# A change to a kernel

A Trainium2 kernel in raw Bass for eight cores. Each change is traced through the code before it is run; then its result is given, and at the end why.

## The inputs

The reference program's inputs, by name, type and shape, before any split over the cores:

~~~text
L0_attn_x: float32 [8, 512, 256]
L0_attn_norm_w: float32 [256]
L0_attn_norm_b: float32 [256]
L0_attn_in_w: float32 [256, 1024]
L0_attn_in_b: float32 [1024]
L0_attn_conv_w: float32 [512, 4]
L0_attn_conv_b: float32 [512]
L0_attn_bc_w: float32 [512, 32]
L0_attn_bc_b: float32 [32]
L0_attn_dtr_w: float32 [512, 16]
L0_attn_dtr_b: float32 [16]
L0_attn_dt_w: float32 [16, 512]
L0_attn_dt_b: float32 [512]
L0_attn_out_w: float32 [512, 256]
L0_attn_out_b: float32 [256]
L0_ffn_wqkv: float32 [2, 256, 1536]
L0_ffn_q_scale: float32 [2, 64]
L0_ffn_k_scale: float32 [2, 64]
L0_ffn_wo: float32 [2, 512, 256]
L0_ffn_ln_g: float32 [2, 256]
L0_ffn_ln_b: float32 [2, 256]
L0_ffn_w1: float32 [2, 256, 1364]
L0_ffn_b1: float32 [2, 1364]
L0_ffn_w2: float32 [2, 682, 256]
L0_ffn_b2: float32 [2, 256]
L1_attn_Wq: float32 [256, 1024]
L1_attn_Wk: float32 [256, 1024]
L1_attn_Wv: float32 [256, 1024]
L1_attn_Wf: float32 [256, 1024]
L1_attn_Wb: float32 [256, 16]
L1_attn_A_log: float32 [16]
L1_attn_dt_bias: float32 [1024]
L1_attn_Wg: float32 [256, 1024]
L1_attn_bg: float32 [1024]
L1_attn_Wo: float32 [1024, 256]
L1_attn_norm_w: float32 [64]
L1_ffn_W1: float32 [1024, 256]
L1_ffn_W2: float32 [256, 1024]
L1_ffn_ln_g: float32 [256]
L1_ffn_ln_b: float32 [256]
L1_ffn_router_W: float32 [128, 256]
L1_ffn_router_b: float32 [128]
L1_ffn_raw_U: float32 [128, 256]
L1_ffn_raw_V: float32 [128, 256]
L1_ffn_gamma: float32 [1, 1, 256]
~~~

## The kernel

This version passes the check below. Parts that the changes do not touch are left out, as marked.

~~~python
from contextlib import ExitStack
import numpy as np
import concourse.bass as bass
from concourse import mybir
F32 = mybir.dt.float32
BF16 = mybir.dt.bfloat16
ACT = mybir.ActivationFunctionType
ALU = mybir.AluOpType
AX = mybir.AxisListType.X
P = 128
CORES = 8
B, L, H = 1, 512, 256
NT = L // P
HC = H // P
# ... lines 15 to 17 left out
DEPTH, NH, DH, WIN = 2, 8, 64, 128
FI = NH * DH
FC = FI // P
HID = int(H * 4 * 2 / 3)
UC = -(-HID // P)
# ... lines 23 to 47 left out
    after = (i[None, :] > i[:, None]).astype(np.float32)
# ... lines 49 to 60 left out
class Banks:
# ... lines 62 to 64 left out
        for i, (key, engine) in enumerate(products):
# ... lines 66 to 72 left out
    def claim(self, pe, key):
        before = self.place[key] - len(self.banks)
        if before >= 0:
            pe.wait_ge(self.emptied_sem[self.by[before]], self.nth[before])
        return self.bank(key)
    def filled(self, eng, key):
        eng.wait_ge(self.filled_sem, self.place[key] + 1)
        return self.bank(key)
    def emptied(self, eng, key):
        i = self.place[key]
        eng.wait_ge(self.emptied_sem[self.by[i]], self.nth[i])
class Memory:
# ... lines 85 to 99 left out
    def over(self, homes, name, shape, dt=F32):
        for before, after in zip(homes, homes[1:]):
            assert self.home[before][1] == self.home[after][0], homes
# ... lines 103 to 144 left out
def block_products():
# ... lines 146 to 150 left out
    for g, (l, t) in enumerate(ATT):
# ... lines 152 to 163 left out
        out += [(("nT",) + ATT[g - 1], "act")] if g else []
        out += [(("wo", l, t), "dve")]
    out += hidden(1, 2) + [(("down", 1, 2), "dve"), (("nT", 1, 3), "act")] + hidden(1, 3) + [(("out", 1), "dve"), (("down", 1, 3), "dve")]
# ... lines 167 to 172 left out
def stage_one(nc, ctx, block, ps, mem, w, consts):
# ... lines 174 to 183 left out
    wo = [sb(f"wo{l}", [P, FC, H]) for l in range(DEPTH)]
    w1 = [sb(f"w1_{l}", [P, HC, 2 * HID]) for l in range(DEPTH)]
    w2 = [sb(f"w2_{l}", [P, UC, H]) for l in range(DEPTH)]
    out_w = sb("out_w", [P, IC, H])
# ... lines 188 to 201 left out
    zero_row = zeros[0:1, :]
    xf = sb("xf", [P, NT, H])
    xs = sb("xs", [P, NT, H])
# ... lines 205 to 216 left out
    nT = hid[:, NH * 2 * P + UC * P:].rearrange("p (c t) -> p c t", c=HC)
# ... lines 218 to 253 left out
    FB = Banks(block_products(), [ps[:, i, :] for i in range(FFN_BANKS)], sem("blk_filled"),
               {"act": sem("blk_act_emptied"), "dve": sem("blk_dve_emptied")})
# ... lines 256 to 260 left out
    shifted = [[sem(f"shifted_{l}_{t}") for t in range(NT)] for l in range(DEPTH)]
# ... lines 262 to 309 left out
    loads = {"x": [(xs[:], x_rows[0])], "ident": [(ident, const("ident"))]}
    for l in range(DEPTH):
        loads[f"qkv{l}"] = [(wqkv[l][:], wide(w["L0_ffn_wqkv"][l]))]
        loads[f"wo{l}"] = [(wo[l][:], wide(w["L0_ffn_wo"][l]))]
        loads[f"ffn{l}"] = [
            (w1[l][:], wide(w["L0_ffn_w1"][l])),
            (w2[l][:, 0:UC - 1], wide(w["L0_ffn_w2"][l, 0:(UC - 1) * P])),
            (w2[l][0:LAST, UC - 1], w["L0_ffn_w2"][l, (UC - 1) * P:HID]),
            (w2[l][LAST:LAST + 1, UC - 1], w["L0_ffn_b2"][l:l + 1]),
            (cols["ln_g"][:, l * HC:(l + 1) * HC], w["L0_ffn_ln_g"][l].rearrange("(c p) -> p c", p=P)),
            (cols["ln_b"][:, l * HC:(l + 1) * HC], w["L0_ffn_ln_b"][l].rearrange("(c p) -> p c", p=P)),
        ]
        for part in range(2):
            at, b1 = (2 * l + part) * UC, w["L0_ffn_b1"][l, part * HID:(part + 1) * HID]
            loads[f"ffn{l}"] += [
                (cols["b1"][:, at:at + UC - 1], b1[0:(UC - 1) * P].rearrange("(c p) -> p c", p=P)),
                (cols["b1"][0:LAST, at + UC - 1:at + UC], b1[(UC - 1) * P:HID].unsqueeze(1)),
            ]
    loads["window"] = [(window_table, const("window"))]
    loads["rope"] = [(rope_table, const("rope")), (scales[:, 0], w["L0_ffn_q_scale"].partition_broadcast(P)),
                     (scales[:, 1], w["L0_ffn_k_scale"].partition_broadcast(P))]
    loads["ssm_in"] = [(in_w[:], wide(w["L0_attn_in_w"])), columns("norm_w"), columns("norm_b"), columns("in_b")]
    loads["conv"] = [(conv_w[:], w["L0_attn_conv_w"].rearrange("(c p) k -> p c k", p=P)), columns("conv_b")]
    loads["ssm_rates"] = [
        (bcr_w[:, :, 0:NS], wide(w["L0_attn_bc_w"][:, 0:NS])),
        (bcr_w[:, :, 32:32 + NS], wide(w["L0_attn_bc_w"][:, NS:2 * NS])),
        (bcr_w[:, :, 64:64 + DTR], wide(w["L0_attn_dtr_w"])),
        (dt_w[:], w["L0_attn_dt_w"]), columns("dt_b"),
        (small_b[0:NS, :], w["L0_attn_bc_b"][0:NS].unsqueeze(1)),
        (small_b[32:32 + NS, :], w["L0_attn_bc_b"][NS:2 * NS].unsqueeze(1)),
        (small_b[64:64 + DTR, :], w["L0_attn_dtr_b"].unsqueeze(1)),
    ]
    loads["ssm_out"] = [(out_w[:], wide(w["L0_attn_out_w"])), (w2[1][LAST + 1:LAST + 2, UC - 1], w["L0_attn_out_b"].unsqueeze(0))]
    ORDER = ("x", "ident", "ssm_in", "conv", "qkv0", "rope", "window", "ssm_rates", "wo0", "ffn0", "qkv1", "wo1", "ffn1",
             "ssm_out")
    assert set(ORDER) == set(loads)
    loaded = {group: sem("loaded_" + group) for group in ORDER}
    def loads_done(eng, *groups):
        for group in groups:
            eng.wait_ge(loaded[group], 16 * len(loads[group]))
    def load_row(sp, n):
        if n >= 2:
            sp.wait_ge(bx_ready, 2 * (n - 1))
        sp.dma_start(brow[:, n % 2, :], rows_b[n].partition_broadcast(P)).then_inc(b_loaded[n % 2], 16)
    def rows_free(sp, point):
        j = HALF_AT.get(point)
        if j is not None and j % 2 and (j + 7) // 2 < NS:
            load_row(sp, (j + 7) // 2)
    def load_next(sp, group):
        for dst, src in later.loads[group]:
            sp.dma_start(dst, src).then_inc(later.loaded[group], 16)
    def out_bank(t):
        return (FB.bank(("out", 1)) if t // 2 else CB.bank(("out", 0)))[:, t % 2 * H:(t % 2 + 1) * H]
    @block.sync
    def _(sp):
        with nc.allow_non_contiguous_dma(reason="per-feature vectors as columns, once"):
            for group in ORDER:
                for dst, src in loads[group]:
                    sp.dma_start(dst, src).then_inc(loaded[group], 16)
            sp.wait_ge(memset_done, 1)
            for g, (l, t) in enumerate(ATT):
                if g == 0:
                    MB.emptied(sp, ("mean",))
                    sp.dma_start(rows_b, bcr[:, 0, :]).then_inc(b_stored, 16)
                    sp.wait_ge(b_stored, 16)
                    load_row(sp, 0)
                    load_row(sp, 1)
                if g == 1:
                    load_row(sp, 2)
                    load_row(sp, 3)
                if g == 3:
                    FB.filled(sp, ("v", 0, NT - 1))
                    MB.filled(sp, ("dt", IC - 1))
                    load_next(sp, "queries")
                if g == 6:
                    FB.filled(sp, ("down", 0, NT - 1))
                    load_next(sp, "setup")
                    load_next(sp, "hidden")
                if g == 7:
                    FB.filled(sp, ("v", 1, NT - 1))
                    load_next(sp, "keys")
# ... lines 391 to 401 stand in the diff
            for i in range(2):
                FB.filled(sp, ("nT", 1, NT - 2 + i))
                sp.dma_start(xs[:, NT - 2 + i], x_rows[0][:, NT - 2 + i]).then_inc(x_again[1 + i], 16)
            FB.filled(sp, ("h", 1, NT - 1, HIDDEN_BANKS - 1))
            load_next(sp, "down")
    @block.tensor
    def _(pe):
        def mm(out, lhsT, rhs, first, last):
            return pe.matmul(out, lhsT, rhs, start=first, stop=last)
        def close(product, banks):
            product.then_inc(banks.filled_sem, 1)
        def turn(banks, key, source, n):
            bank = banks.claim(pe, key)
            for i in range(n):
                last = pe.transpose(bank[:, i * P:(i + 1) * P], source(i), ident)
            close(last, banks)
        def ssm_inputs():
            pe.wait_ge(opening["zn"], NT)
            for c in range(HC):
                turn(MB, ("zT", c), lambda t: zs[:, t, c * P:(c + 1) * P], NT)
            MB.emptied(pe, ("zT", HC - 1))
            loads_done(pe, "ssm_in")
            ssm_project("xb", 0)
        def ssm_project(name, first_chunk, chunks=range(IC)):
            for f in chunks:
                bank = MB.claim(pe, (name, f))
                at = (first_chunk + f) * P
                for c in range(HC):
                    last = mm(bank, in_w[:, c, at:at + P], zT[:, c, :], c == 0, c == HC - 1)
                close(last, MB)
        def ssm_rows():
            pe.wait_ge(xa_ready, IC)
            loads_done(pe, "ssm_rates")
            bank = FB.claim(pe, ("BCR",))
            for c in range(IC):
                last = mm(bank[0:64 + DTR, :], bcr_w[:, c, :], xa[:, c, :], c == 0, c == IC - 1)
            close(last, FB)
        def ssm_rates():
            pe.wait_ge(steps_ready, 1)
            for c in range(IC):
                bank = MB.claim(pe, ("dt", c))
                close(mm(bank, dt_w[:, c * P:(c + 1) * P], bcr[:, 2, :], True, True), MB)
        def ssm_mean():
            bank = MB.claim(pe, ("mean",))
            pe.wait_ge(dt_ready, IC)
            for c in range(IC):
                last = mm(bank[0:NS, :], mean_w[:], dt[:, c, :], c == 0, c == IC - 1)
            close(last, MB)
        def ssm_row(point):
            j = HALF_AT.get(point)
            if j is None or j % 2 == 0 and j or j == HALVES - 1:
                return
            n = (j + 1) // 2
            if n == 0:
                pe.wait_ge(c_split, 1)
            bank = CB.claim(pe, ("Crow", n))
            close(mm(bank, pick3[:, n:n + 1].to_broadcast([64 + NS, P]), bc3[:, 0, :], True, True), CB)
        def features(l, t):
            if l:
                FB.emptied(pe, ("down", l - 1, t))
            else:
                pe.wait_ge(opening["xn"], t + 1)
            rows = xf if l else xs
            turn(FB, ("hT", l, t), lambda c: rows[:, t, c * P:(c + 1) * P], HC)
        def project(l, t, names):
            FB.emptied(pe, ("hT", l, t))
            if t == 0:
                loads_done(pe, f"qkv{l}")
            for name in names:
                i = "qkv".index(name)
                bank = FB.claim(pe, (name, l, t))
                for c in range(HC):
                    last = mm(bank, hT[:, c * L + t * P:c * L + (t + 1) * P], wqkv[l][:, c, i * FI:(i + 1) * FI],
                              c == 0, c == HC - 1)
                close(last, FB)
        def turn_qk(l, t):
            g = l * NT + t
            for i, name in enumerate(("qT", "kT")):
                pe.wait_ge(qk_ready, g + 1)
                turn(FB, (name, l, t), lambda p: qk[:, i, p * P:(p + 1) * P], PAIRS)
        def scores(l, t):
            g = l * NT + t
# ... lines 484 to 530 left out
        def attend_out(l, t):
            bank = FB.claim(pe, ("wo", l, t))
            FB.emptied(pe, ("oT", l, t))
            if t == 0:
                loads_done(pe, f"wo{l}")
            for c in range(FC):
                last = mm(bank[:, 0:H], oT[:, c, :], wo[l][:, c, :], c == 0, c == FC - 1)
# ... lines 538 to 541 left out
        def ffn_in(l, t):
            pe.wait_ge(n_ready, l * NT + t + 1)
            turn(FB, ("nT", l, t), lambda c: xs[:, t, c * P:(c + 1) * P], HC)
        def ffn_hidden(l, t):
            if t == 0:
                loads_done(pe, f"ffn{l}")
            FB.emptied(pe, ("nT", l, t))
            for b in range(HIDDEN_BANKS):
                bank = FB.claim(pe, ("h", l, t, b)).rearrange("p (s i t) -> p s i t", s=2, i=2)
                for i in range(2):
                    f = 2 * b + i
                    m = P if f < UC - 1 else LAST
                    for side, at in enumerate((HID, 0)):
                        for c in range(HC):
                            last = mm(bank[0:m, side, i, :], w1[l][:, c, at + f * P:at + f * P + m], nT[:, c, :],
                                      c == 0, c == HC - 1)
                close(last, FB)
        def ffn_down(l, t):
            bank = FB.claim(pe, ("down", l, t))
            for f in range(UC):
# ... lines 562 to 564 left out
                last = mm(bank[:, 0:H], u[0:m, f, :], w2[l][0:m, f, :], f == 0, f == UC - 1)
# ... lines 566 to 627 left out
    def _(act):
# ... lines 629 to 693 left out
                i = n * IC + c
                if i == 0:
                    act.wait_ge(dt_ready, IC)
                    MB.emptied(act, ("mean",))
                if i >= 2:
                    act.wait_ge(scanned, i - 1)
                run(decay[:, i % 2, :], dt[:, c, :], ACT.Exp, scale=-(n + 1.0)).then_inc(decay_ready, 1)
        def decays(point):
            j = HALF_AT.get(point)
            if j is None:
                return
            if j == 0:
                write_decays(0)
            if j + 1 < HALVES:
                write_decays(j + 1)
        def features(l, t):
            src = FB.filled(act, ("hT", l, t))[:, 0:HC * P]
            free(run(hT_write[:, :, t * P:(t + 1) * P], split3(src, HC), ACT.Copy), FB)
        def square(l, t, i):
            g = l * NT + t
            bank = FB.filled(act, ("qk"[i], l, t))
            if g:
                act.wait_ge(rotated, g)
            run(sq[:, i, :], bank, ACT.Square).then_inc(sq_ready, 1)
        def values(l, t):
            free(run(vv[:, (l * NT + t) % 3, :], FB.filled(act, ("v", l, t)), ACT.Copy), FB)
        def turned_qk(l, t):
            for key, dst in ((("qT", l, t), qT[:]), (("kT", l, t), kT[:, (l * NT + t) % 2])):
                free(run(dst, split3(FB.filled(act, key), PAIRS), ACT.Copy), FB)
        def attention(l, t):
            g = l * NT + t
            lo = 0 if t else P
            def exps(p):
                act.wait_ge(smax_ready, g * PAIRS + p + 1)
                bank = split3(FB.filled(act, ("s", l, t, p)), 2)
                if g:
                    FB.filled(act, ("pT",) + ATT[g - 1] + (p,))
                for h in range(2):
                    last = run(sm[:, p, h, lo:2 * P], bank[:, h, lo:], ACT.Exp, bias=nmax[:, p, h:h + 1],
                               accum_out=rsum[:, p, h:h + 1])
                free(last, FB)
            def take(p):
                src = FB.filled(act, ("pT", l, t, p)).rearrange("p (h k q) -> p h k q", h=2, k=2)
                k = 0 if t else 1
                first, last = score_heads(p)
                free(run(pT[:, first:last + 1:2, k:2, :], src[:, :, k:2, :], ACT.Copy), FB)
            ahead = ATT[g + 1] if g + 1 < TILES else None
            if ahead and ahead[0]:
                features(*ahead)
            for p in range(PAIRS):
                exps(p)
            if ahead:
                square(*ahead, 0)
            take(0)
            take(1)
            if g == 0:
                rates()
            if ahead:
                values(*ahead)
            decays((l, t, "A"))
            take(2)
            if g:
                inverse_deviation(*ATT[g - 1])
            if ahead:
                square(*ahead, 1)
            take(3)
            widen_sums(g)
            decays((l, t, "B"))
            if behind(g):
                ffn_gates(*behind(g))
            tables.hold(ACT.Exp)
            if ahead:
                inverse_norms(g + 1)
            src = FB.filled(act, ("rb", l, t))
            if g:
                FB.filled(act, ("wo",) + ATT[g - 1])
            free(run(oT[:], split3(src, FC), ACT.Copy), FB)
            decays((l, t, "C"))
            if ahead:
                turned_qk(*ahead)
# ... lines 774 to 779 stand in the diff
                pairs = rsum[:, 2 * a:2 * a + 2, :].rearrange("p b i -> p i b")
                dst = rwide[:, 2 * a * P:2 * (a + 1) * P].rearrange("p (i b d) -> p i b d", i=2, b=2)
                last = run(dst, pairs.unsqueeze(3).to_broadcast([P, 2, 2, DH]), ACT.Copy)
            last.then_inc(rwide_ready, 1)
        def stage_two_norms():
            later.loads_done(act, "queries", "setup")
            run(later.squares, later.ubasis[:], ACT.Square, accum_out=later.unit[:, 0:1]).then_inc(later.prep["squares"], 1)
            act.wait_ge(later.prep["squares"], 1)
            run(later.squares, later.vbasis[:], ACT.Square, accum_out=later.unit[:, 1:2]).then_inc(later.prep["squares"], 1)
            run(later.rate[:], later.rate[:], ACT.Exp).then_inc(later.prep["rate_exp"], 1)
        def stage_two_decays(heads):
            act.wait_ge(later.prep["rates"], 1)
            for h in heads:
                last = run(later.decay_s[:, h, :], later.const("gap"), ACT.Exp, scale=later.rate[:, h:h + 1])
            last.then_inc(later.prep["decays"], 1)
        def stage_two_steps():
            rate = later.rate
            for j in range(LH // 2):
                run(later.decay_q[:, j, :], later.const("steps"), ACT.Exp, scale=rate[:, LH + j:LH + j + 1])
            run(later.decay_k[:], rate[:, 0:LH], ACT.Exp, scale=later.const("tail"))
            run(later.decay_all[:], rate[:, LH:], ACT.Exp, scale=float(P))
        def ffn_features(l, t):
            if t == 0:
                loads_done(act, f"ffn{l}")
            src = FB.filled(act, ("nT", l, t))
            for c in range(HC):
                at = l * HC + c
                last = run(nT[:, c, :], src[:, c * P:(c + 1) * P], ACT.Identity,
                           scale=cols["ln_g"][:, at:at + 1], bias=cols["ln_b"][:, at:at + 1])
            free(last, FB)
        def ffn_gates(l, t):
            g = l * NT + t
            tables.hold(ACT.Gelu)
            if g:
                FB.emptied(act, ("h",) + ATT[g - 1] + (HIDDEN_BANKS - 1,))
            for f in range(UC):
                m = P if f < UC - 1 else LAST
                at = (2 * l + 1) * UC + f
                src = FB.filled(act, ("h", l, t, f // 2)).rearrange("p (s i t) -> p s i t", s=2, i=2)
                run(gl[0:m, f, :], src[0:m, 0, f % 2, :], ACT.Gelu, bias=cols["b1"][0:m, at:at + 1]).then_inc(gelu_ready, 1)
        tables.hold(ACT.Exp)
        act.wait_ge(memset_done, 1)
        inverse_root(rstd[:], var[:], opening["var"], 1, rstd_ready)
        for t in range(NT):
            features(0, t)
        inverse_root(rstd[:], var[:], opening["var"], 2, rstd_ready)
        ssm_inputs()
        square(0, 0, 0)
        square(0, 0, 1)
        values(0, 0)
        conv_silus()
        inverse_norms(0)
        ssm_rows()
        gate_silus()
        tables.hold(ACT.Exp)
        turned_qk(0, 0)
        for l, t in ATT:
            attention(l, t)
        stage_two_norms()
        ffn_gates(1, 2)
        tables.hold(ACT.Exp)
        decays(("tail", 0))
        inverse_deviation(1, 3)
        ffn_features(1, 3)
        decays(("tail", 1))
        stage_two_decays(range(LH - UC))
        ffn_gates(1, 3)
        tables.hold(ACT.Exp)
        stage_two_steps()
        FB.emptied(act, ("h", 1, NT - 1, HIDDEN_BANKS - 1))
        stage_two_decays(range(LH - UC, LH))
    @block.vector
    def _(dve):
        chain = Chain(dve, dve_chain)
        norms = [0]
        def tt(out, a, b, op):
            return nc.vector.tensor_tensor(out, a, b, op)
        def norm_statistics(src, tiles, step, ready):
            cut = slice(tiles[0], tiles[-1] + 1)
            for t in tiles:
# ... lines 860 to 976 left out
        def attention(l, t):
# ... lines 978 to 1014 left out
            add_rows(("wo", l, t), t)
# ... lines 1016 to 1033 left out
        def add_rows(key, t):
            if key == ("wo", 0, 0):
                dve.wait_ge(xf_ready, 1)
            tt(xf[:, t, :], xf[:, t, :], FB.filled(dve, key)[:, 0:H], ALU.add)\
                .then_inc(FB.emptied_sem["dve"], 1)
        def norm_starts(l, t):
            dve.wait_ge(shifted[l][t], 16 * 3)
            norm_statistics(xs, [t], chain, var_ready)
        def norm_ends(l, t):
            dve.wait_ge(rstd_ready, 3 + l * NT + t)
            norm_rows(xs, xs, [t], n_ready)
# ... lines 1045 to 1069 left out
        opening_norm(xs, xs, opening["xn"], 1)
        loads_done(dve, "ident")
        dve.wait_ge(opening["xn"], NT)
        opening_norm(xs, zs, opening["zn"], 2)
# ... lines 1074 to 1102 left out
    def _(pool):
# ... lines 1104 to 1162 left out
        def add_x(i, tiles, key):
            pool.wait_ge(x_again[i], 16)
            FB.emptied(pool, key)
            nc.gpsimd.tensor_tensor(xf[:, tiles], xf[:, tiles], xs[:, tiles], ALU.add).then_inc(x_added, 1)
        pool.wait_ge(opening["xn"], NT)
        nc.gpsimd.tensor_copy(xf[:], xs[:]).then_inc(xf_ready, 1)
# ... lines 1169 to 1182 left out
        add_x(2, slice(3, 4), ("wo", 1, 3))
# ... lines 1184 to 1186 left out
    def add_last(dve, t):
# ... lines 1188 to 1192 left out
        added = nc.vector.tensor_tensor(xf[:, t, :], xf[:, t, :], out_bank(t), ALU.add)
# ... lines 1194 to 1201 left out
    before = Tensors()
    before.banks = [CB.bank(("Crow", NS - 1)), decay[:, 0, :], decay[:, 1, :], FB.bank(("h", 1, NT - 1, 2)),
                    FB.bank(("h", 1, NT - 1, 1)), CB.bank(("out", 0)), FB.bank(("down", 1, NT - 1)), FB.bank(("out", 1))]
    before.ident, before.xf, before.add_last, before.tables = ident, xf, add_last, tables
    before.last_down, before.biases = later_steps["down"], later_steps["biases"]
    return before, later
# ... lines 1208 to 1213 left out
def mixer_products():
# ... lines 1215 to 1221 left out
    out += [(("q", f), "act") for f in range(KC)] + [(("uT",), "act")] + [(("nT", c), "act") for c in range(HC)]
# ... lines 1223 to 1239 left out
def stage_two_state(nc, ctx, mem, w, consts):
# ... lines 1241 to 1246 left out
    s.wq, s.router, s.ubasis, s.vbasis, s.uT = over(
        ["wqkv0"], ("wq", [P, HC, KD]), ("router", [P, HC, NB]), ("ubasis", [P, H]), ("vbasis", [P, H]), ("uT", [P, HC, NB]))
# ... lines 1249 to 1257 left out
    s.gamma, s.qd = over(["bcr_w", "dt_w", "turned", "rest"], ("gamma", [P, H]), ("qd", [P, KC, P]))
# ... lines 1259 to 1263 left out
    s.wo, = over(["vv", "qT"], ("wo", [P, KC, H]))
    s.w2t, s.beta, s.top, s.mass, s.kn, s.stat, s.mv, s.var, s.rstd = over(
        ["w1_1"], ("w2t", [P, FFC, H]), ("beta", [P, NT, LH]), ("top", [P, NT, TOPK]),
        ("mass", [P, 4, NT]), ("kn", [P, NT, LH]), ("stat", [P, NT, 6]), ("mv", [P, NT, 2]), ("var", [P, NT]),
        ("rstd", [P, NT]))
    s.xn, = over(["xs"], ("xn", [P, NT, H]))
    s.zn, = over(["hT"], ("zn", [P, NT, H]))
    s.xT, = over(["brow"], ("xT", [P, HC, L]))
    s.nT, = over(["qk"], ("nT", [P, HC, L]))
# ... lines 1273 to 1291 left out
    s.loads = {
# ... lines 1293 to 1303 left out
        "values_gates": [(s.wv1[:], wide("L1_attn_Wv")[:, 1]), (s.wg[:], wide("L1_attn_Wg")),
                         (s.wo[:], wide("L1_attn_Wo"))],
# ... lines 1306 to 1313 left out
    s.prep = {step: sem("prep_" + step) for step in ("squares", "rate_exp", "rates", "unit_max", "unit_roots", "decays",
                                                     "decays_masked", "biases", "basis", "wo")}
# ... lines 1316 to 1323 left out
def stage_two(nc, ctx, block, ps, before, s, result):
    ident, xi, tables = before.ident, before.xf, before.tables
    wq, wk, wf, wg, wb, wo, w1t, w2t, router = s.wq, s.wk, s.wf, s.wg, s.wb, s.wo, s.w1t, s.w2t, s.router
# ... lines 1327 to 1329 left out
    xn, zn, xT, nT, qT, big, beta, r = s.xn, s.zn, s.xT, s.nT, s.qT, s.big, s.beta, s.r
# ... lines 1331 to 1335 left out
    hzT = nT[:, 0, :]
# ... lines 1337 to 1341 left out
    BK = Banks(mixer_products(), before.banks, sem("filled"),
# ... lines 1343 to 1379 left out
    def _(pe):
# ... lines 1381 to 1401 left out
        def routing():
            BK.emptied(pe, ("nT", HC - 1))
            bank = BK.claim(pe, ("r",))
            for t in range(NT):
                at = slice(t * P, (t + 1) * P)
                for c in range(HC):
                    last = mm(bank[:, at], nT[:, c, at], router[:, c, :], c == 0, c == HC - 1)
# ... lines 1409 to 1479 left out
        def result_hidden(t):
            at = slice(t * P, (t + 1) * P)
            bank = BK.claim(pe, ("y", t))[:, 0:H]
# ... lines 1483 to 1485 left out
        def result_mixed(t):
            bank = BK.bank(("y", t))[:, 0:H]
            for i in range(2):
                BK.emptied(pe, ("ss", t, i))
                for c in range(4 * i, 4 * i + 4):
                    last = mm(bank, oT[:, c, :], wo[:, c, :], False, c == KC - 1)
# ... lines 1492 to 1500 left out
        before.last_down()
# ... lines 1502 to 1513 left out
        for c in range(HC):
            turn(("nT", c), lambda t: zn[:, t, c * P:(c + 1) * P], NT)
# ... lines 1516 to 1540 left out
        pe.wait_ge(s.prep["wo"], 1)
# ... lines 1542 to 1554 left out
    def _(act):
# ... lines 1556 to 1600 left out
        for c in range(HC):
            take(nT[:, c, :], ("nT", c), ACT.Identity, scale=col[:, c:c + 1], bias=col[:, HC + c:HC + c + 1])
# ... lines 1603 to 1633 left out
    def _(dve):
# ... lines 1635 to 1688 left out
        def add_result(t):
            tt(xi[:, t, :], xi[:, t, :], BK.filled(dve, ("y", t))[:, 0:H], ALU.add)\
# ... lines 1691 to 1711 left out
        for t in range(NT):
            before.add_last(dve, t)
# ... lines 1714 to 1717 left out
        before.biases()
# ... lines 1719 to 1728 left out
        nc.vector.tensor_scalar(wo[:], wo[:], col[:, 2 * HC:2 * HC + 1], None, ALU.mult).then_inc(s.prep["wo"], 1)
# ... lines 1730 to 1820 left out
def kernel(**inputs):
# ... lines 1822 to 1838 left out
    result = nc.dram_tensor("result", (B, L, H), F32, kind="ExternalOutput").ap()
# ... lines 1840 to 1843 left out
~~~

## The check

Each version is built for the chip and then run in the instruction-level simulator with its race detector on. The run must end, and the outputs must be finite and agree with the reference within bounds. A version can fail by a data race, a semaphore race, a deadlock, NaN or inf, wrong values, a read of memory that it has not written, or a refusal by the build. The simulator fills memory that was never written with NaN and refuses most reads of bytes that still belong to an earlier tile. The race detector takes semaphore waits and drains, with what follows from them, as order. Queue order serves between TensorE's matmuls and transposes, except in the row-tile case below; on another engine it does not order a compute instruction's write after an earlier compute instruction's read, whatever the distance. It also counts as data races, when nothing orders them, two engines on one PSUM bank and 32-partition quadrant, reads included; two matmuls from different row tiles of one tiling mode into one bank and quadrant; and two Pool instructions in which different Q7 cores both read or both write the same 16 partitions, the cores being counted from each operand's start partition. A wait on an engine's compute instruction covers its earlier compute instructions. Most reads of SBUF or PSUM bytes last written under another tensor's name are refused, padding included.

## Change 1, to the kernel above

~~~diff
--- before.py
+++ after.py
@@ -391,11 +391,6 @@
                     FB.emptied(sp, ("k", 1, NT - 1))
                     load_next(sp, "decay_gates")
                     sp.dma_start(xs[:, 0:2], x_rows[0][:, 0:2]).then_inc(x_again[0], 16)
-                FB.emptied(sp, ("wo", l, t))
-                sp.dma_start(xs[:, t, 0:P], xf[:, t, 0:P]).then_inc(shifted[l][t], 16)
-                sp.dma_start(xs[1:P, t, P:H], xf[0:P - 1, t, P:H]).then_inc(shifted[l][t], 16)
-                before = xf[P - 1:P, t - 1, P:H] if t else zero_row
-                sp.dma_start(xs[0:1, t, P:H], before).then_inc(shifted[l][t], 16)
                 for part in "ABCD":
                     rows_free(sp, (l, t, part))
             load_next(sp, "values_gates")
@@ -774,6 +769,11 @@
             if g:
                 ffn_features(*ATT[g - 1])
             decays((l, t, "D"))
+            FB.emptied(act, ("wo", l, t))
+            nc.scalar.dma_start(xs[:, t, 0:P], xf[:, t, 0:P]).then_inc(shifted[l][t], 16)
+            nc.scalar.dma_start(xs[1:P, t, P:H], xf[0:P - 1, t, P:H]).then_inc(shifted[l][t], 16)
+            before = xf[P - 1:P, t - 1, P:H] if t else zero_row
+            nc.scalar.dma_start(xs[0:1, t, P:H], before).then_inc(shifted[l][t], 16)
         def widen_sums(g):
             act.wait_ge(rinv_ready, g + 1)
             for a in range(2):
~~~

### Trace

1. The diff, hunk by hunk.
   - Hunk 1, in the sync loop: removes `FB.emptied(sp, ("wo", l, t))` and the three copies from `xf` (and `zero_row`) into `xs[:, t]`, each adding 16 to `shifted[l][t]`.
   - Hunk 2, at the end of ACT's `attention(l, t)`, after `decays((l, t, "D"))`: adds the same wait and the same three copies through `nc.scalar.dma_start`. Regions, semaphores and increments are unchanged.

2. Operands. Plain copies are allowed on the ACT queue; no cast or transpose is asked. Shapes: `[128,128]`, `[127,128]`, `[1,128]`. `zero_row` comes from `zeros`; ACT has `act.wait_ge(memset_done, 1)` before its tiles. The name `before` is local to `attention` and no other line there uses it. `shifted[l][t]` still reaches 48, as `dve.wait_ge(shifted[l][t], 16 * 3)` asks.

3. Can ACT's new wait block itself? At g=0 ACT waits until DVE has added `("wo",0,0)`. PE needs `oT`, whose ACT copy stands earlier in the same call. In `block_products` the `wo` entry closes the trip of g, after `("nT",) + ATT[g - 1]`, which ACT empties in `ffn_features(*ATT[g - 1])`, also earlier. At g=4, `ffn_gates(*behind(g))`, the widened sums and `turned_qk(*ahead)` all precede the wait. At g=7 nothing ahead is needed. DVE's lines ahead of `add_rows` are left out, so a hidden need for a later ACT step cannot be excluded, but the printed lines show no cycle.

4. Are the copies ordered for their own data? `wo` emptied means that `xf[:, t]` is written. For t=1 the row from tile 0 was written by an earlier DVE add, covered by the later increment. `xs[:, t]` in layer 1 was last read for `nT` of layer 0, transposes well before `wo` of layer 1. These accesses keep the wait they had.

5. What else did the removed wait order? SP is one program, so the wait for trip g stood ahead of everything in trip g+1. At g=0 to 6 it held SP until each `wo` was added. The loads at g=3 and g=6 have waits of their own: `FB.filled(sp, ("v", 0, NT - 1))` and `FB.filled(sp, ("down", 0, NT - 1))`. Some of their destinations are left out.

6. At g=7 SP runs `FB.filled(sp, ("v", 1, NT - 1))`, `FB.emptied(sp, ("k", 1, NT - 1))`, then `sp.dma_start(xs[:, 0:2], x_rows[0][:, 0:2])`. This overwrites `xs` tiles 0 and 1. Their last readers are PE's `turn(FB, ("nT", l, t), lambda c: xs[:, t, ...])` for (1,0) and (1,1). Do the two waits cover the read for (1,1)?

7. Tile (1,3) is `ahead` while ACT runs g=6: `values(*ahead)` takes `v(1,3)` in the middle of that call. `nT(1,1)` is taken by `ffn_features(*ATT[g - 1])` near the end of the same call. The product list agrees: in trip g=6, `nT(1,1)` is appended just before `wo(1,2)`, and ACT takes `v(1,3)` earlier. So `v(1,3)` filled and `k(1,3)` emptied do not imply that `nT(1,1)` is filled.

8. Before, SP had passed `FB.emptied(sp, ("wo", 1, 2))` at the end of g=6. PE completes matmuls in order, as the Trainium skill's tensor engine page states, and `wo(1,2)` follows `nT(1,1)`. That removed wait was what held the overwrite back.

9. Does another SP wait replace it? The remaining waits are in `rows_free`, through `sp.wait_ge(bx_ready, 2 * (n - 1))`. These exist only for odd j with `(j + 7) // 2 < NS`, hence stop before the last halves. They count a scan product, not transposes. `HALF_AT` and the `bx_ready` increments are left out, so an accidental order is possible, but no printed line gives one.

10. Consequence: the reload of `xs[:, 0:2]` can land while PE transposes `xs[:, 1]`. Starting the copies on another queue gives no order either: the skill's DMA page says only a completion semaphore does. The later reloads of tiles 2 and 3 wait for their own `nT` products and are sound.

11. Weighing: the new ACT wait looks free of a cycle; the copies are legal and ordered. The lost wait leaves the reload of `xs[:, 0:2]` unordered against the transposes of tile (1,1). A detector that works from semaphore order would be expected to report that as a data race, ahead of any wrong value.

Verdict before the run: it fails with a data race (chance of passing: 10 in 100).

### Result

The version failed with a data race.

~~~text
RaceCondition: Single-core race (core 0)
WRITE(one_xs_71) without proper synchronization with prior op READ(one_xs_71) which is PE instruction #706, but this WRITE is only synchronized with PE instructions through #691. The current op is SDMA packets on HWDGE queue of SP (qSPDynamicHW) engines 0,1,2,3,4,5,6,7,8,9,10,11,12,13,14,15 (#84 on engine 0).
Prior Instruction I-1310 :  PE Matmult wait:S[one_blk_dve_emptied]>=48 out=[dt.float32@ps_set+1024:[[4096, 128], [1, 128]]] in=[dt.float32@one_ident_50_set:[[128, 128], [1, 128]], dt.float32@one_xs_71_set+256:[[1024, 128], [1, 128]]] start_tensor_calc=True stop_tensor_calc=True is_transpose=True tile_size=(128, 128) tile_position=(0, 0) 
Current Instruction I-269 :  SP DMACopy out=[dt.float32@one_xs_71_set:[[1024, 128], [256, 2], [1, 256]]] in=[dt.float32@in_L0_attn_x_set:[[256, 128], [32768, 2], [1, 256]]] queue=qSPDynamicHW mode=Copy oob_is_err=True cce_op=AluOpType.bypass single_packet=False ant_dge_precooked=True  update:S[one_x_again_0]+=16
~~~

## Trying a fix

Steps 6 to 8: I-269 is the `x_again[0]` reload, I-1310 (#706) the `nT(1,1)` transpose at `xs+256`; SP knows PE through #691. Restoring SP's removed wait also guards `values_gates` over `vv`. Pool's `add_x` lost same-queue order behind the row copies reading `xf`, so it needs `shifted`, unless its wait for DVE's add already orders it behind them.

~~~diff
--- before.py
+++ after.py
@@ -392,4 +392,5 @@
                     load_next(sp, "decay_gates")
                     sp.dma_start(xs[:, 0:2], x_rows[0][:, 0:2]).then_inc(x_again[0], 16)
+                FB.emptied(sp, ("wo", l, t))
                 for part in "ABCD":
                     rows_free(sp, (l, t, part))
@@ -1163,4 +1164,5 @@
         def add_x(i, tiles, key):
             pool.wait_ge(x_again[i], 16)
+            pool.wait_ge(shifted[1][min(i + 2, NT - 1)], 16 * 3)
             FB.emptied(pool, key)
             nc.gpsimd.tensor_tensor(xf[:, tiles], xf[:, tiles], xs[:, tiles], ALU.add).then_inc(x_added, 1)
~~~

SP again passes `wo(1,2)`, which follows `nT(1,1)` on PE, before the reload, while all three copies stay on ACT. Pool now adds tiles 0 and 1 only after `shifted[1][2]`, and tile 2 only after `shifted[1][3]`, each reaching 48. The new risk is a deadlock: ACT copies after its D decays, and the placement of the first `add_x` calls is left out. They likely stand late enough, since they already wait for late reloads. Chance of passing: 77 in 100.

The patched version passed the check.

The run confirms that SP's restored wait removes the reported race and that the copies can stay on ACT without deadlock; the patched version was not run on a chip. It cures the fault but over-orders: SP is held in trips 0 to 5 as well, where no printed load is shown to need it, though some destinations are left out. "so it needs `shifted`" is too broad. For tile 3 the new Pool wait adds nothing: the reload behind `x_again[2]` waits for `nT(1,3)`, which PE makes only after DVE has waited for `shifted[1][3]`. For tile 2 the reload waits only for `nT(1,2)`, while the third copy of trip 7 still reads the last row of `xf[:, 2]`, but `add_x` also waits for DVE's add of `down(1,2)`, which DVE makes after it has waited for `shifted[1][3]`. The `add_x` calls for tiles 0 to 2 are left out.

## Why change 1 failed

An overwrite must be ordered after the buffer's last read, and starting it from another program gives no such order. Before the change that order was indirect: DVE's add of a later `wo` product implied that PE's earlier transposes had completed, because PE completes in order.

A chip has the same hazard: the skill's overview calls unsynchronised access to one memory by independent engines real, so a fast load can change what PE transposes.

The trace in hindsight. The forecast was right. Steps 6 to 8 decided it. Step 5's "At g=0 to 6 it held SP" leaves out trip 7: that trip's wait, for `wo(1,3)`, also stood before `load_next(sp, "values_gates")`. The patched version restores it inside the loop, and the trace never examined that load. Step 9 leaned on left-out `HALF_AT` and `bx_ready` lines, and step 3 on DVE lines not shown. Step 4's "These accesses keep the wait they had" and step 11's "the copies are legal and ordered" do not look at Pool's later write of `xf`, which here stays ordered behind the copies through DVE's waits on `shifted`. On SP's queue a reload's write came after the reads of the copies before it in each ring, and Pool waits for that reload; on ACT's queue the copies lose this order. The message settles step 9: no remaining SP wait reached the transpose. Step 3's doubt about a cycle is eased by the patched version, which keeps the copies and their wait on ACT and passes.

To carry over. When DMA copies move to another queue and take their wait along, list every later DMA on the old queue, and check that other waits still order it after the last conflicting use of each buffer that it touches. Check too whether a later write of the copies' own sources relied on the old queue's order.
